# A change to a kernel

A Trainium2 kernel in raw Bass. Each change is traced through the code before it is run; then its result is given, and at the end why.

## The inputs

From the reference program:

~~~python
kernel_name = 'mk_conv_seq_d2_conv_nhwc256_r2_12be40'
~~~

The reference program's inputs, by name, type and shape:

~~~text
x: float32 [16, 32, 32, 128]
L0_conv_w_perc: float32 [384, 1, 3, 3]
L0_conv_b_perc: float32 [384]
L0_conv_w_up1: float32 [256, 384, 1, 1]
L0_conv_b_up1: float32 [256]
L0_conv_w_up2: float32 [128, 256, 1, 1]
L0_conv_b_up2: float32 [128]
L0_conv_w_qkv: float32 [384, 128]
L0_conv_b_qkv: float32 [384]
L1_conv_gamma: float32 [128]
L1_conv_beta: float32 [128]
L1_conv_Wq: float32 [128, 128]
L1_conv_bq: float32 [128]
L1_conv_Wk: float32 [128, 128]
L1_conv_bk: float32 [128]
L1_conv_Wv: float32 [128, 128]
L1_conv_bv: float32 [128]
L1_conv_Wp: float32 [128, 128]
L1_conv_bp: float32 [128]
~~~

## The kernel

This version passes the check below. Parts that the changes do not touch are left out, as marked.

~~~python
from contextlib import ExitStack
import concourse.bass as bass
from concourse import mybir
F32 = mybir.dt.float32
F32R = mybir.dt.float32r
ALU = mybir.AluOpType
ACT = mybir.ActivationFunctionType
AX = mybir.AxisListType
B, H, W, C = 16, 32, 32, 128
PIX = H * W
TILES = PIX // 128
HALF = PIX // 2
ROWS = H // 2
HP, WP = H + 2, W + 2
QUADS = H // 4
NT = 6
WINO = (1, 2, 3, 4, 0, 5)
WIN = 6 * WP
D = 2 * C
GROUP = C // 8
EPS = 1e-3
SCALE = float(C) ** -0.5
MASKED = -1e30
CONST_W = 128 + WIN + 128
class Count:
    def __init__(self, handle, per_image, unit=1):
        self.handle, self.per_image, self.unit = handle, per_image, unit
    def after(self, n, e):
        value = n * (self.per_image * self.unit) + (e + 1) * self.unit
        return self.handle, max(value, 0) if isinstance(value, int) else value
# ... lines 31 to 42 left out
LAST_BANK_OF = {(u, e): bank for u, e, bank in LAST_PLAN}
STAGE_OF = dict(xt=0, conv=1, up2=1, q=1, k=1, v=1, av=2, at=2, gn=2, qq=2, kk=2, vv=2, xbt=3, pv=3, ft=3)
# ... lines 45 to 50 stand in the diff
        self.a, self.b, self.c, self.d = it, it + 1, it + 2, it + 3
        self.fixed = isinstance(it, int)
    def active(self, stage, back=0):
        if not self.fixed:
            return True
        return 0 <= self.it - back + 3 - stage < B
    def previous_user(self, user, e):
        plan = LAST_PLAN if is_last(self.it) else BANK_PLAN
        at = [(u, x) for u, x, _ in plan].index((user, e))
        return self.last_user(plan[at][2], [(u, x, b) for u, x, b in plan[:at]]) or (user, -1, 0)
    def last_user(self, bank, earlier_in_turn=()):
        before = [(u, x, 0) for u, x, b in earlier_in_turn if b == bank][::-1]
        whole = [(u, x) for u, x, b in BANK_PLAN if b == bank][::-1]
        for back in range(1, 5):
            before += [(u, x, back) for u, x in whole]
        for u, x, back in before:
            if self.active(STAGE_OF[u], back):
                return u, x, self.it - back + 3 - STAGE_OF[u]
        return None
def conv_seq_kernel(nc, ins, out):
    ctx = ExitStack()
    with ctx:
        def sb(name, shape, dt=F32):
            return ctx.enter_context(nc.sbuf_tensor(name, shape, dt))
        def count(name, per_image, unit=1):
            return Count(ctx.enter_context(nc.semaphore(name)), per_image, unit)
# ... lines 77 to 80 left out
        def placed(name, shape, offset, dt=F32):
            return nc.alloc_sbuf_tensor_at(name, shape, dt, offset=offset)
        const = sb("const", [128, CONST_W])
        ident, mask, group_avg = const[:, 0:128], const[:, 128:128 + WIN], const[:, 128 + WIN:CONST_W]
        minus_half = sb("minus_half", [128, 1])
        wperc = sb("wperc", [128, 3, 3, 3])
        wperc_g = sb("wperc_g", [128, 3, NT, 3])
        cols = sb("cols", [128, 24])
        b_perc, b_up1, b_up2, b_qkv = cols[:, 0:3], cols[:, 3:5], cols[:, 5:6], cols[:, 6:9]
        gamma, beta, bq1, bk1, bv1, bp1 = (cols[:, 9 + k:10 + k] for k in range(6))
        b_hid, bq0_s, bq1_s, b_tot = cols[:, 15:17], cols[:, 17:18], cols[:, 18:19], cols[:, 19:20]
        bv0_row = sb("bv0_row", [128, 128])
        wc_hi, wc_lo = (sb(f"wc_{p}", [128, NT, 3, D], F32R) for p in ("hi", "lo"))
        w2_hi, w2_lo = (sb(f"w2_{p}", [128, 2, 128], F32R) for p in ("hi", "lo"))
        w0_hi, w0_lo = (sb(f"w0_{p}", [128, 3, 128], F32R) for p in ("hi", "lo"))
        w1_hi, w1_lo = (sb(f"w1_{p}", [128, 3, 128], F32R) for p in ("hi", "lo"))
        x_in = sb("x_in", [128, TILES, 128])
        xp = sb("xp", [128, HP, WP])
        t_hi = sb("t_hi", [128, NT, QUADS, WP], F32R)
        t_at = region("t_mem", NT * QUADS * WP)
        t_f = placed("t_f", [128, NT, QUADS, WP], t_at)
        t_lo = placed("t_lo", [128, NT, QUADS, WP], t_at, F32R)
# ... lines 103 to 108 left out
        h_hi, h_lo = (sb(f"h_{p}", [128, HALF], F32R) for p in ("hi", "lo"))
        q_hi, q_lo = (sb(f"q_{p}", [128, PIX], F32R) for p in ("hi", "lo"))
        kp_hi, kp_lo = (sb(f"kp_{p}", [128, HP, WP], F32R) for p in ("hi", "lo"))
        v_full = sb("v_full", [128, 4, 128])
        v_hl = sb("v_hl", [128, TILES, 2, 128], F32R)
        v_halo = sb("v_halo", [128, TILES // 2, 2, 128], F32R)
# ... lines 115 to 120 left out
        pn_halo = sb("pn_halo", [128, 384])
# ... lines 122 to 129 left out
        neg_var, var_eps, rstd, gn_a, gn_nb = (gn[:, k:k + 1] for k in range(5))
        xn_hi, xn_lo = placed("xn_hi", [128, PIX], pt_at, F32R), placed("xn_lo", [128, PIX], p_at, F32R)
        qq_hi, qq_lo = (sb(f"qq_{p}", [128, PIX], F32R) for p in ("hi", "lo"))
        kk_hi, kk_lo = (sb(f"kk_{p}", [128, PIX], F32R) for p in ("hi", "lo"))
        vv_hi, vv_lo = (sb(f"vv_{p}", [128, TILES, 128], F32R) for p in ("hi", "lo"))
# ... lines 135 to 138 left out
        et_at = region("et_mem", 2 * TILES * HALF)
        et_hi, et_lo = (placed(f"et_{p}", [128, TILES, HALF], et_at + 4 * TILES * HALF * k, F32R)
# ... lines 141 to 146 stand in the diff
        ps_s = ctx.enter_context(nc.psum_tensor("ps_s", [128, PIX], F32))
        ps_t = ctx.enter_context(nc.psum_tensor("ps_t", [128, PIX], F32))
        work_all = ctx.enter_context(nc.psum_tensor("work", [128, 4 * HALF], F32))
        work = [work_all[:, k * HALF:(k + 1) * HALF] for k in range(4)]
        def bank(user, idx, n=None):
# ... lines 152 to 157 left out
        pe = {u: count(f"pe_{u}", k) for u, k in dict(
            xt=2, conv=6, up2=2, q=2, k=2, v=2, av=4, at=4, gn=1, qq=2, kk=2, vv=2, xbt=2, pv=4,
# ... lines 160 to 180 left out
        kk_hi_ready, kk_lo_ready = count("kk_hi_ready", 2), count("kk_lo_ready", 2)
        vv_hi_ready, vv_lo_ready = count("vv_hi_ready", 2), count("vv_lo_ready", 2)
        r_tok_ready = count("r_tok_ready", 2)
# ... lines 184 to 197 stand in the diff
        FREED_BY["as"] = masked_ready
        def bank_free(turn, user, idx):
            return read_by(*turn.previous_user(user, idx))
# ... lines 201 to 208 left out
        x_view = ins["x"].rearrange("b (t r) w c -> (r w) (b t) c", r=4)
        out_view = out.rearrange("b (t r) w c -> (r w) (b t) c", r=4)
# ... lines 211 to 220 stand in the diff
            with eng.Fori(1, B - 3) as i:
                turn_program(Turn(i))
            for it in (B - 3, B - 2, B - 1):
                turn_program(Turn(it))
        @block.sync
# ... lines 226 to 238 stand in the diff
                    sp.wait_ge(*o_ready.after(a, 0))
                    sp.dma_start(out_view[:, bass.ds(a * TILES, 4), :], o_sb[:, :, :]).then_inc(stored.handle, 16)
# ... lines 241 to 262 left out
        def _(te):
# ... lines 264 to 268 left out
            def xt(turn, k):
                n = turn.d
                te.wait_ge(*x_loaded.after(n, 0))
                te.wait_ge(*bank_free(turn, "xt", k))
                for t in range(4):
                    mm = te.transpose(bank("xt", k)[:, t * 128:(t + 1) * 128], x_in[:, 4 * k + t, :], ident)
                mm.then_inc(pe["xt"].handle, 1)
            def conv(turn, k):
                n, i = turn.c, WINO[k]
# ... lines 278 to 285 stand in the diff
                        xs = [t[:, k, :, dx:dx + W] for t in (t_hi, t_lo)]
                        ws = [wc[:, k, dx, m * 128:(m + 1) * 128] for wc in (wc_hi, wc_lo)]
                        mm = mm3(dst, ws, xs, dx == 0, dx == 2)
                mm.then_inc(pe["conv"].handle, 1)
            def up2(turn, half):
                n = turn.c
# ... lines 292 to 298 stand in the diff
                mm.then_inc(pe["up2"].handle, 1)
# ... lines 300 to 313 stand in the diff
                mm.then_inc(pe[user].handle, 1)
            def q(turn, half):
                project(turn, "q", half, turn.c, h_lo_ready, (w0_hi[:, 0], w0_lo[:, 0]), (h_hi, h_lo))
# ... lines 317 to 320 left out
            def local_scores(turn, j):
# ... lines 322 to 325 left out
                for u in range(2):
                    t = 2 * j + u
                    dst = bank("as", j)[:, u * WIN:(u + 1) * WIN]
                    qs = [x[:, t * 128:(t + 1) * 128] for x in (q_hi, q_lo)]
                    ks = [x[:, 4 * t:4 * t + 6, :].rearrange("p r w -> p (r w)") for x in (kp_hi, kp_lo)]
                    mm = mm3(dst, qs, ks)
                mm.then_inc(pe["as"].handle, 1)
            def local_probs_t(turn, j):
# ... lines 334 to 338 left out
                for u in range(2):
                    mm = te.transpose(bank("at", j)[:, (2 + u) * 128:(3 + u) * 128],
                                      pn_halo[:, u * 128:(u + 1) * 128], ident)
                mm.then_inc(pe["at"].handle, 1)
            def local_values(turn, j):
# ... lines 344 to 349 left out
                for u in range(2):
                    t = 2 * j + u
                    mm = mm3(bank("av", j)[:, u * 128:(u + 1) * 128], (v_hl[:, t, 0, :], v_hl[:, t, 1, :]),
                             (pt_hi[:, u, :], pt_lo[:, u, :]), False, u == 1)
                mm.then_inc(pe["av"].handle, 1)
# ... lines 355 to 360 stand in the diff
            def qq(turn, half):
                project(turn, "qq", half, turn.b, xn_lo_ready, (w1_hi[:, 0], w1_lo[:, 0]), (xn_hi, xn_lo))
            def kk(turn, half):
                project(turn, "kk", half, turn.b, xn_lo_ready, (w1_hi[:, 1], w1_lo[:, 1]), (xn_hi, xn_lo))
            def vv(turn, half):
                project_pixels(turn, "vv", half, turn.b, xn_lo_ready, (w1_hi[:, 2], w1_lo[:, 2]), (xn_hi, xn_lo))
            def residual_t(turn, half):
# ... lines 368 to 370 left out
                for t in range(4):
                    pix = slice((4 * half + t) * 128, (4 * half + t + 1) * 128)
                    mm = te.transpose(bank("xbt", half, n)[:, t * 128:(t + 1) * 128], y[:, pix], ident)
                mm.then_inc(pe["xbt"].handle, 1)
            def scores(n, t):
# ... lines 376 to 384 left out
                for half in range(2):
                    keys = slice(half * HALF, (half + 1) * HALF)
                    mm = mm3(score_tile(n, t)[:, keys], [x[:, t * 128:(t + 1) * 128] for x in (qq_hi, qq_lo)],
                             [x[:, keys] for x in (kk_hi, kk_lo)])
                mm.then_inc(pe["s"].handle, 1)
            def probs_t(n, t):
                te.wait_ge(*e_ready.after(n, t))
                te.wait_ge(*et_lo_ready.after(n, t - 1))
                for kt in range(TILES):
                    mm = te.transpose(ps_t[:, kt * 128:(kt + 1) * 128], e[:, kt * 128:(kt + 1) * 128], ident)
                mm.then_inc(pe["t"].handle, 1)
            def values(turn, j):
# ... lines 397 to 400 left out
                for kt in range(TILES):
                    mm = mm3(bank("pv", j, n)[:, 0:256], (vv_hi[:, kt, :], vv_lo[:, kt, :]),
                             (et_hi[:, kt, cols_], et_lo[:, kt, cols_]), kt == 0, kt == TILES - 1)
                mm.then_inc(pe["pv"].handle, 1)
            def final_t(turn, half):
                n = turn.a
                te.wait_ge(*a_t_ready.after(n, 2 * half + 1))
                te.wait_ge(*bank_free(turn, "ft", half))
# ... lines 409 to 437 stand in the diff
                if p3:
# ... lines 439 to 533 left out
            run_turns(te, turn_program)
        @block.scalar
# ... lines 536 to 541 stand in the diff
                act.activation(inside(xp, k), bank("xt", k)[:, :].rearrange("p (r w) -> p r w", r=ROWS), ACT.Copy) \
                   .then_inc(xp_ready.handle, 1)
            def t_hi_part(n, k):
                two = slice(2 * k, 2 * k + 2)
                act.wait_ge(*(t_ready.after(n, k - 1) if k else t_one_ready.after(n, 0)))
                act.wait_ge(*pe["conv"].after(n - 1, 2 * k + 1))
                act.activation(t_hi[:, two, :, 1:1 + W], t_f[:, two, :, 1:1 + W], ACT.Copy).then_inc(t_hi_ready.handle, 1)
            def take(n, k, row):
                act.wait_ge(*pe["conv"].after(n, k))
                act.wait_ge(*g_lo_ready.after(n - 1, 3))
                act.activation(u[:, :, :, row, :], bank("conv", k)[:, :]
                               .rearrange("p (m r w) -> p m r w", m=2, r=QUADS), ACT.Copy).then_inc(taken.handle, 1)
            def u_half(k):
                return u[:, k % 2, (k // 2) * 4:(k // 2) * 4 + 4].rearrange("p g r w -> p (g r w)")
            def gelu(n, k, fixed):
# ... lines 557 to 563 stand in the diff
                act.wait_ge(*pe["up2"].after(n, k // 2 - 1))
                act.activation(g_hi[:, k % 2, :], u_half(k), ACT.Copy).then_inc(g_hi_ready.handle, 1)
            def h_hi_half(n, k):
# ... lines 567 to 569 left out
                act.activation(h_hi[:, :], h[:, cols_], ACT.Copy).then_inc(h_hi_ready.handle, 1)
# ... lines 571 to 638 left out
            def a_t_part(n, j):
                act.wait_ge(*pe["pv"].after(n, j))
# ... lines 641 to 673 stand in the diff
                if p3:
                    residual(a, 0)
# ... lines 676 to 771 left out
        def _(pool):
            def minus(dst, full, hi):
                return pool.tensor_tensor(dst, full, hi, ALU.subtract)
            def differences(n):
                pool.wait_ge(*xp_ready.after(n, 1))
                for r in (1, 2, 0, 3):
                    ins_ = pool.tensor_tensor(d2[:, r], xp[:, r + 2:r + 31:4, 1:1 + W], xp[:, r:r + 29:4, 1:1 + W],
                                              ALU.subtract)
                    if r in (2, 3):
                        ins_.then_inc(d_ready.handle, 1)
            def transform(n):
                pool.wait_ge(*t_mid_ready.after(n, 0))
                pool.wait_ge(*pe["conv"].after(n - 1, 5))
                pool.tensor_tensor(t_f[:, 0, :, 1:1 + W], d4[:, 1], d4[:, 0], ALU.add)
                pool.tensor_tensor(t_f[:, 1, :, 1:1 + W], d4[:, 1], d4[:, 0], ALU.subtract).then_inc(t_one_ready.handle, 1)
            def t_lo_part(n, k):
                two = slice(2 * k, 2 * k + 2)
                pool.wait_ge(*t_hi_ready.after(n, k))
                minus(t_lo[:, two, :, 1:1 + W], t_f[:, two, :, 1:1 + W], t_hi[:, two, :, 1:1 + W].bitcast(F32)) \
                    .then_inc(t_lo_ready.handle, 1)
# ... lines 792 to 796 left out
            def h_lo_half(n, k):
                cols_ = slice(k * HALF, (k + 1) * HALF)
                pool.wait_ge(*h_hi_ready.after(n, k))
                minus(h_lo[:, :], h[:, cols_], h_hi[:, :].bitcast(F32)).then_inc(h_lo_ready.handle, 1)
# ... lines 801 to 804 left out
            def inverse_deviation(n):
                pool.wait_ge(*gn_step.after(n, 4))
                pool.tensor_tensor(rstd, var_eps, minus_half[:, :], ALU.pow).then_inc(rstd_ready.handle, 1)
            def xn_lo_half(n, k):
# ... lines 809 to 833 stand in the diff
                if p1:
# ... lines 835 to 858 left out
        def _(dve):
            def transform_even(n):
                dve.wait_ge(*xp_ready.after(n, 1))
                dve.scalar_tensor_tensor(d4[:, 0], xp[:, 1:30:4, 1:1 + W], -4.0, xp[:, 3:32:4, 1:1 + W],
                                         ALU.mult, ALU.add)
                dve.scalar_tensor_tensor(d4[:, 1], xp[:, 2:31:4, 1:1 + W], -4.0, xp[:, 4:33:4, 1:1 + W],
                                         ALU.mult, ALU.add).then_inc(t_mid_ready.handle, 1)
            def transform_two(n):
                dve.wait_ge(*d_ready.after(n, 0))
                dve.wait_ge(*pe["conv"].after(n - 1, 5))
                for k, two in ((2, 2.0), (3, -2.0)):
                    ins_ = dve.scalar_tensor_tensor(t_f[:, k, :, 1:1 + W], d2[:, 1], two, d2[:, 2], ALU.mult, ALU.add)
                ins_.then_inc(t_ready.handle, 1)
            def transform_ends(n):
                dve.wait_ge(*d_ready.after(n, 1))
                for k in range(2):
                    ins_ = dve.scalar_tensor_tensor(t_f[:, 4 + k, :, 1:1 + W], d2[:, k], -4.0, d2[:, 2 + k],
                                                    ALU.mult, ALU.add)
                ins_.then_inc(t_ready.handle, 1)
            own = ctx.enter_context(nc.semaphore("set_own"))
            done = [0]
            def step(ins_):
# ... lines 881 to 905 stand in the diff
                row = u[:, :, :, difference_row, :]
                dve.wait_ge(*pe["conv"].after(n, k))
                dve.wait_ge(*taken.after(n, k // 2))
                dve.tensor_tensor(u[:, :, :, sum_row, :], row, product(k), ALU.add).then_inc(u_step.handle, 1)
                dve.tensor_tensor(row, row, product(k), ALU.subtract).then_inc(u_step.handle, 1)
            def combine(n, row, factor, other, last):
                dve.wait_ge(*u_step.after(n, last))
                dve.scalar_tensor_tensor(u[:, :, :, row, :], u[:, :, :, other, :], factor, u[:, :, :, row, :],
                                         ALU.mult, ALU.add).then_inc(u_step.handle, 1)
            def combine_own(n, row, factor, other, last):
                dve.wait_ge(*u_step.after(n, last))
# ... lines 917 to 924 stand in the diff
                   .then_inc(u_step.handle, 1)
            def h_half(n, k):
# ... lines 927 to 940 left out
            def k_lo_half(n, k):
                inside = (slice(None), slice(1 + k * ROWS, 1 + (k + 1) * ROWS), slice(1, 1 + W))
                dve.wait_ge(*k_hi_ready.after(n, k))
                biased_lo(kp_lo[inside], bank("k", k)[:, :].rearrange("p (r w) -> p r w", r=ROWS),
                          b_qkv[:, 1:2], kp_hi[inside].bitcast(F32)).then_inc(k_lo_ready.handle, 1)
            def v_half(n, k):
                dve.wait_ge(*pe["v"].after(n, k))
                dve.wait_ge(*v_lo_ready.after(n, k - 1))
                dve.tensor_tensor(v_full[:, :, :], bank("v", k)[:, :].rearrange("p (t c) -> p t c", t=4),
                                  bv0_row[:, :].rearrange("p (a c) -> p a c", a=1).broadcast_to([128, 4, 128]),
# ... lines 951 to 956 stand in the diff
                                  mask.rearrange("p (a k) -> p a k", a=1).broadcast_to([128, 2, WIN]),
                                  ALU.add).then_inc(masked_ready.handle, 1)
# ... lines 959 to 964 left out
            def local_norm(n, j):
# ... lines 966 to 974 left out
                ins_ = dve.tensor_tensor(halo, pair[:, :, 0:6:5, 1:1 + W], rec.broadcast_to([128, 2, 2, W]), ALU.mult)
# ... lines 976 to 1026 left out
                dve.tensor_tensor(vv_lo[:, 4 * k:4 * k + 4, :], bank("vv", k)[:, :].rearrange("p (t c) -> p t c", t=4),
                                  vv_hi[:, 4 * k:4 * k + 4, :].bitcast(F32), ALU.subtract) \
# ... lines 1029 to 1034 left out
            def et_lo_tile(n, t):
                cols_ = slice((t % 4) * 128, (t % 4 + 1) * 128)
                dve.wait_ge(*et_hi_ready.after(n, t))
                dve.tensor_tensor(et_lo[:, :, cols_], ps_t[:, :].rearrange("p (k c) -> p k c", k=TILES),
                                  et_hi[:, :, cols_].bitcast(F32), ALU.subtract).then_inc(et_lo_ready.handle, 1)
            def output(n, k):
# ... lines 1041 to 1047 left out
                for t in range(4):
                    ins_ = dve.scalar_tensor_tensor(o_sb[:, t, :], bank("ft", k, n)[:, t * 128:(t + 1) * 128],
# ... lines 1050 to 1086 stand in the diff
                if p2:
                    local_mask(b, 0)
# ... lines 1089 to 1202 left out
    const = np.zeros((128, CONST_W), np.float32)
    const[:, 0:128] = np.eye(128)
    row, col = np.arange(128) // W, np.arange(128) % W
    key_row, key_col = np.arange(WIN) // WP, np.arange(WIN) % WP
    dy, dx = key_row[None] - row[:, None], key_col[None] - col[:, None]
# ... lines 1208 to 1212 left out
    cols = [np.asarray(inputs[name]).reshape(128, k) if name == "L0_conv_b_perc"
            else np.asarray(inputs[name]).reshape(k, 128).T for name, k in _COLS]
# ... lines 1215 to 1223 left out
~~~

## The check

Each version is built for the chip and then run in the instruction-level simulator with its race detector on. The run must end, and the outputs must be finite and agree with the reference within bounds. A version can fail by a data race, a semaphore race, a deadlock, NaN or inf, wrong values, a read of memory that it has not written, or a refusal by the build. The simulator fills memory that was never written with NaN and refuses most reads of bytes that still belong to an earlier tile.

## Change 1, to the kernel above

~~~diff
--- before.py
+++ after.py
@@ -45,6 +45,8 @@
 STAGE_OF["as"] = 2
 def is_last(n):
     return isinstance(n, int) and n == B - 1
+def is_first(n):
+    return isinstance(n, int) and n == 0
 class Turn:
     def __init__(self, it):
         self.it = it
@@ -141,6 +143,7 @@
                         for k, p in enumerate(("hi", "lo")))
         wc_f = placed("wc_f", [128, NT, 3, D], et_at)
         w_up1_t = placed("w_up1_t", [128, 3, D], et_at + 4 * NT * 3 * D)[:, :, :]
+        diag = placed("diag", [128, 2, 3, 3, 128], et_at + 4 * (NT + 1) * 3 * D)
         r_tok = sb("r_tok", [128, TILES, 128])
         a_t = sb("a_t", [128, HALF])
         o_sb = sb("o_sb", [128, 4, 128])
@@ -184,14 +187,20 @@
         max1_ready, e_ready, et_hi_ready, et_lo_ready = (
             count("max1_ready", 8), count("e_ready", 8), count("et_hi_ready", 8), count("et_lo_ready", 8))
         a_t_ready, rec1_ready, o_ready = count("a_t_ready", 4), count("rec1_ready", 2), count("o_ready", 2)
-        loads_first = ctx.enter_context(nc.semaphore("loads_first"))
-        loads = ctx.enter_context(nc.semaphore("loads"))
-        set_pe = ctx.enter_context(nc.semaphore("set_pe"))
-        set_dve = ctx.enter_context(nc.semaphore("set_dve"))
-        set_act = ctx.enter_context(nc.semaphore("set_act"))
-        set_pool = ctx.enter_context(nc.semaphore("set_pool"))
-        set_first = ctx.enter_context(nc.semaphore("set_first"))
-        set_wc = ctx.enter_context(nc.semaphore("set_wc"))
+        ident_loaded, taps_loaded, cols_loaded, up1_loaded, const_loaded, loads = (
+            count(name, 1, 16) for name in ("ident_loaded", "taps_loaded", "cols_loaded", "up1_loaded", "const_loaded", "loads"))
+        up1_turned, up1_ready, diag_ready, fold_ready = (
+            count("up1_turned", 1), count("up1_ready", 1), count("diag_ready", 2), count("fold_ready", 2))
+        taps_ready = count("taps_ready", 2)
+        first_ready, chunk_ready, wc_hi_ready, wc_lo_ready = (
+            count("first_ready", 12), count("chunk_ready", 12), count("wc_hi_ready", NT), count("wc_lo_ready", NT))
+        turned, wv_ready, made, zeroed, scaled = (
+            count("turned", 1), count("wv_ready", 1), count("made", 1), count("zeroed", 1), count("scaled", 1))
+        w2_hi_ready, w2_ready, w0_hi_ready, w0_ready = (
+            count("w2_hi_ready", 1), count("w2_ready", 1), count("w0_hi_ready", 1), count("w0_ready", 1))
+        w1_hi_ready, w1_ready, w1v_hi_ready, w1v_ready, biases_ready = (
+            count("w1_hi_ready", 1), count("w1_ready", 1), count("w1v_hi_ready", 1), count("w1v_ready", 1),
+            count("biases_ready", 1))
         FREED_BY = dict(xt=xp_ready, conv=u_step, up2=h_ready, q=q_lo_ready, k=k_lo_ready, v=v_ready,
                         at=pt_lo_ready, av=y_ready, gn=gn_step, qq=qq_lo_ready, kk=kk_lo_ready,
                         vv=vv_lo_ready, xbt=r_tok_ready, pv=a_t_ready, ft=o_ready)
@@ -211,10 +220,11 @@
         w_up1 = e[:, 0:768].rearrange("p (m f) -> p m f", m=2)
         w_up2 = y[:, 0:256]
         w_qkv = y[:, 256:640].rearrange("p (m c) -> p m c", m=3)
-        wv_t, wvp = y[:, 640:768], y[:, 768:896]
+        wv_t = y[:, 640:768]
+        folded = (ps_t[:, 0:3 * D].rearrange("p (x d) -> p x d", x=3), ps_s[:, 0:3 * D].rearrange("p (x d) -> p x d", x=3))
         wl1 = r_tok[:, 0:4, :]
         block = ctx.enter_context(nc.Block())
-        N_LOADS_FIRST, N_LOADS = 4, 7
+        N_LOADS = 7
         def run_turns(eng, turn_program):
             for it in (-2, -1, 0):
                 turn_program(Turn(it))
@@ -226,13 +236,13 @@
         def _(sp):
             def load(dst, src, loaded):
                 sp.dma_start(dst, src).then_inc(loaded, 16)
-            load(w_up1, ins["L0_conv_w_up1"].rearrange("(m p) f a b -> p m (f a b)", m=2), loads_first)
+            load(w_up1, ins["L0_conv_w_up1"].rearrange("(m p) f a b -> p m (f a b)", m=2), up1_loaded.handle)
             load(x_in[:, :, :], x_view[:, 0:TILES, :], x_loaded.handle)
-            load(w_qkv, ins["L0_conv_w_qkv"].rearrange("(m p) c -> p m c", m=3), loads)
+            load(w_qkv, ins["L0_conv_w_qkv"].rearrange("(m p) c -> p m c", m=3), loads.handle)
             load(bv0_row[:, :], ins["L0_conv_b_qkv"][2 * C:3 * C].rearrange("(a c) -> a c", a=1)
-                 .broadcast_to([128, 128]), loads)
+                 .broadcast_to([128, 128]), loads.handle)
             for k, name in enumerate(("Wq", "Wk", "Wv", "Wp")):
-                load(wl1[:, k, :], ins[f"L1_conv_{name}"], loads)
+                load(wl1[:, k, :], ins[f"L1_conv_{name}"], loads.handle)
             def turn_program(turn):
                 a, c, d = turn.a, turn.c, turn.d
                 if turn.active(3):
@@ -278,8 +288,7 @@
                 te.wait_ge(*t_lo_ready.after(n, k // 2))
                 te.wait_ge(*bank_free(turn, "conv", k))
                 if turn.fixed and n == 0:
-                    te.wait_ge(set_act, 1 + 3 * (k + 1))
-                    te.wait_ge(set_pool, 1 + 3 * (k + 1))
+                    te.wait_ge(*wc_lo_ready.after(0, k))
                 for m in range(2):
                     dst = bank("conv", k)[:, m * 256:(m + 1) * 256].rearrange("p (r w) -> p r w", r=QUADS)
                     for dx in range(3):
@@ -292,7 +301,7 @@
                 te.wait_ge(*g_lo_ready.after(n, 2 * half + 1))
                 te.wait_ge(*bank_free(turn, "up2", half))
                 if turn.fixed and n == 0:
-                    te.wait_ge(set_dve, 4)
+                    te.wait_ge(*w2_ready.after(0, 0))
                 for m in range(2):
                     mm = mm3(bank("up2", half)[:, :], (w2_hi[:, m, :], w2_lo[:, m, :]),
                              (g_hi[:, m, :], g_lo[:, m, :]), m == 0, m == 1)
@@ -300,14 +309,20 @@
             def project(turn, user, half, n, ready, w_pair, x_pair):
                 te.wait_ge(*ready.after(n, half))
                 te.wait_ge(*bank_free(turn, user, half))
+                if turn.fixed and n == 0:
+                    te.wait_ge(*weights_of(user).after(0, 0))
                 at = pixels(user, half)
                 mm3(bank(user, half)[:, :], w_pair, [x[:, at:at + HALF] for x in x_pair]) \
                     .then_inc(pe[user].handle, 1)
+            def weights_of(user):
+                return w0_ready if user in ("q", "k", "v") else w1v_ready if user == "vv" else w1_ready
             def pixels(user, half):
                 return 0 if user in ("q", "k", "v") else half * HALF
             def project_pixels(turn, user, half, n, ready, w_pair, x_pair):
                 te.wait_ge(*ready.after(n, half))
                 te.wait_ge(*bank_free(turn, user, half))
+                if turn.fixed and n == 0:
+                    te.wait_ge(*weights_of(user).after(0, 0))
                 for t in range(4):
                     pix = slice(pixels(user, half) + t * 128, pixels(user, half) + (t + 1) * 128)
                     mm = mm3(bank(user, half)[:, t * 128:(t + 1) * 128], [x[:, pix] for x in x_pair], w_pair)
@@ -355,6 +370,8 @@
             def group_moments(turn):
                 n = turn.b
                 te.wait_ge(*gn_step.after(n, 1))
+                if is_first(n):
+                    te.wait_ge(*const_loaded.after(0, 0))
                 te.wait_ge(*bank_free(turn, "gn", 0))
                 te.matmul(bank("gn", 0)[:, 0:2], group_avg, moments[:, :], start=True, stop=True) \
                   .then_inc(pe["gn"].handle, 1)
@@ -409,29 +426,51 @@
                 for t in range(4):
                     mm = te.transpose(bank("ft", half, n)[:, t * 128:(t + 1) * 128], a_t[:, t * 128:(t + 1) * 128], ident)
                 mm.then_inc(pe["ft"].handle, 1)
-            te.wait_ge(loads_first, 16 * N_LOADS_FIRST)
-            for j in range(3):
+            def turn_up1():
+                te.wait_ge(*ident_loaded.after(0, 0))
+                te.wait_ge(*up1_loaded.after(0, 0))
+                for j in range(3):
+                    for m in range(2):
+                        dst = ps_s[:, (2 * j + m) * 128:(2 * j + m + 1) * 128]
+                        mm = te.transpose(dst, w_up1[:, m, j:3 * C:3], ident)
+                mm.then_inc(up1_turned.handle, 1)
+            def fold(k):
+                te.wait_ge(*up1_ready.after(0, 0))
+                te.wait_ge(*diag_ready.after(0, k))
+                for dx in range(3):
+                    for j in range(3):
+                        mm = te.matmul(folded[k][:, dx, :], diag[:, k, j, dx, :], w_up1_t[:, j, :],
+                                       start=(j == 0), stop=(j == 2))
+                mm.then_inc(fold_ready.handle, 1)
+            def turn_weights():
+                te.wait_ge(loads.handle, 16 * N_LOADS)
+                te.wait_ge(*wc_lo_ready.after(0, 0))
                 for m in range(2):
-                    dst = ps_s[:, (2 * j + m) * 128:(2 * j + m + 1) * 128]
-                    mm = te.transpose(dst, w_up1[:, m, j:3 * C:3], ident)
-            mm.then_inc(set_pe, 1)
-            xt(Turn(-3), 0)
-            xt(Turn(-3), 1)
-            te.wait_ge(loads, 16 * N_LOADS)
-            for m in range(2):
-                te.transpose(ps_t[:, m * 128:(m + 1) * 128], w_up2[:, m * 128:(m + 1) * 128], ident)
-            te.transpose(ps_t[:, 256:384], wl1[:, 2, :], ident).then_inc(set_pe, 1)
-            for m in range(3):
-                mm = te.transpose(ps_t[:, HALF + m * 128:HALF + (m + 1) * 128], w_qkv[:, m, :], ident)
-            mm.then_inc(set_pe, 1)
-            te.wait_ge(set_dve, 2)
-            te.matmul(ps_s[:, 0:128], wv_t, wl1[:, 3, :], start=True, stop=True)
-            te.matmul(ps_s[:, 128:129], wl1[:, 3, :], bv1, start=True, stop=True)
-            for m in range(2):
-                for j in range(3):
-                    mm = te.matmul(ps_s[:, 129 + m:130 + m], w_up1_t[:, j, m * 128:(m + 1) * 128],
-                                   b_perc[:, j:j + 1], start=(j == 0), stop=(j == 2))
-            mm.then_inc(set_pe, 1)
+                    te.transpose(ps_t[:, m * 128:(m + 1) * 128], w_up2[:, m * 128:(m + 1) * 128], ident)
+                te.transpose(ps_t[:, 256:384], wl1[:, 2, :], ident)
+                for m in range(3):
+                    mm = te.transpose(ps_t[:, HALF + m * 128:HALF + (m + 1) * 128], w_qkv[:, m, :], ident)
+                mm.then_inc(turned.handle, 1)
+            def make_weights():
+                te.wait_ge(*cols_loaded.after(0, 0))
+                te.wait_ge(*wc_lo_ready.after(0, 1))
+                te.wait_ge(*wv_ready.after(0, 0))
+                te.matmul(ps_s[:, 0:128], wv_t, wl1[:, 3, :], start=True, stop=True)
+                te.matmul(ps_s[:, 128:129], wl1[:, 3, :], bv1, start=True, stop=True)
+                for m in range(2):
+                    for j in range(3):
+                        mm = te.matmul(ps_s[:, 129 + m:130 + m], w_up1_t[:, j, m * 128:(m + 1) * 128],
+                                       b_perc[:, j:j + 1], start=(j == 0), stop=(j == 2))
+                mm.then_inc(made.handle, 1)
+            def turn_setup_program():
+                turn_up1()
+                xt(Turn(-3), 0)
+                xt(Turn(-3), 1)
+                fold(0)
+                fold(1)
+                turn_weights()
+                make_weights()
+            turn_setup_program()
             def turn_program(turn):
                 p0, p1, p2, p3 = (turn.active(k) for k in range(4))
                 a, b = turn.a, turn.b
@@ -536,6 +575,7 @@
         def _(act):
             def x_half(n, k):
                 act.wait_ge(*pe["xt"].after(n, k))
+                act.wait_ge(*zeroed.after(0, 0))
                 act.wait_ge(*d_ready.after(n - 1, 1))
                 act.wait_ge(*t_mid_ready.after(n - 1, 0))
                 act.wait_ge(*h_ready.after(n - 1, 1))
@@ -557,7 +597,7 @@
                 m = k % 2
                 act.wait_ge(*u_step.after(n, 9))
                 if fixed and n == 0:
-                    act.wait_ge(set_dve, 4)
+                    act.wait_ge(*biases_ready.after(0, 0))
                 act.activation(u_half(k), u_half(k), ACT.Gelu, bias=b_hid[:, m:m + 1]).then_inc(g_ready.handle, 1)
             def g_hi_part(n, k):
                 act.wait_ge(*g_ready.after(n, k))
@@ -641,33 +681,77 @@
                 act.wait_ge(*pe["ft"].after(n, j // 2 - 1))
                 act.activation(a_t[:, (j % 2) * 256:(j % 2 + 1) * 256], bank("pv", j, n)[:, 0:256], ACT.Copy) \
                    .then_inc(a_t_ready.handle, 1)
+            def scale_biases():
+                act.wait_ge(*cols_loaded.after(0, 0))
+                act.activation(bq0_s, b_qkv[:, 0:1], ACT.Copy, scale=SCALE)
+                act.activation(bq1_s, bq1, ACT.Copy, scale=SCALE).then_inc(scaled.handle, 1)
+            def take_up1():
+                act.wait_ge(*up1_turned.after(0, 0))
+                act.activation(w_up1_t, ps_s[:, 0:768].rearrange("p (j d) -> p j d", j=3), ACT.Copy) \
+                   .then_inc(up1_ready.handle, 1)
             def fold_first(k):
-                i, dx = WINO[k // 3], k % 3
-                act.activation(wc_f[:, k // 3, dx, :], w_up1_t[:, 0, :], ACT.Copy, scale=wperc_g[:, 0, i, dx:dx + 1]) \
-                   .then_inc(set_first, 1)
-            act.dma_start(const[:, :], ins["const"]).then_inc(loads_first, 16)
+                for dx in range(3):
+                    if dx == 0:
+                        act.wait_ge(*up1_ready.after(0, 0))
+                        act.wait_ge(*taps_ready.after(0, k // 4))
+                    act.activation(wc_f[:, k, dx, :], w_up1_t[:, 0, :], ACT.Copy,
+                                   scale=wperc_g[:, 0, WINO[k], dx:dx + 1]).then_inc(first_ready.handle, 1)
+            def wc_hi_unit(k):
+                if k < 2:
+                    act.wait_ge(*fold_ready.after(0, k))
+                    act.activation(wc_hi[:, k], folded[k], ACT.Copy).then_inc(wc_hi_ready.handle, 1)
+                else:
+                    act.wait_ge(*chunk_ready.after(0, 3 * (k - 2) + 2))
+                    act.activation(wc_hi[:, k], wc_f[:, k], ACT.Copy).then_inc(wc_hi_ready.handle, 1)
+            def take_wv():
+                act.wait_ge(*turned.after(0, 0))
+                act.activation(wv_t, ps_t[:, 256:384], ACT.Copy).then_inc(wv_ready.handle, 1)
+            def w2_hi_part():
+                act.wait_ge(*turned.after(0, 0))
+                act.activation(w2_hi[:, :, :], ps_t[:, 0:256].rearrange("p (m c) -> p m c", m=2), ACT.Copy) \
+                   .then_inc(w2_hi_ready.handle, 1)
+            def w0_hi_part():
+                act.wait_ge(*turned.after(0, 0))
+                act.activation(w0_hi[:, 0, :], ps_t[:, HALF:HALF + 128], ACT.Copy, scale=SCALE)
+                act.activation(w0_hi[:, 1:3, :], ps_t[:, HALF + 128:HALF + 384].rearrange("p (m c) -> p m c", m=2), ACT.Copy) \
+                   .then_inc(w0_hi_ready.handle, 1)
+            def w1_hi_part():
+                act.wait_ge(loads.handle, 16 * N_LOADS)
+                act.activation(w1_hi[:, 0, :], wl1[:, 0, :], ACT.Copy, scale=SCALE)
+                act.activation(w1_hi[:, 1, :], wl1[:, 1, :], ACT.Copy).then_inc(w1_hi_ready.handle, 1)
+            def w1v_hi_part():
+                act.wait_ge(*made.after(0, 0))
+                act.activation(w1_hi[:, 2, :], ps_s[:, 0:128], ACT.Copy).then_inc(w1v_hi_ready.handle, 1)
+            act.dma_start(const[:, 0:128], ins["const"][:, 0:128]).then_inc(ident_loaded.handle, 16)
             act.dma_start(wperc[:, :, :, :].rearrange("p j y x -> p (j y x)"),
-                          ins["L0_conv_w_perc"].rearrange("(c j) a y x -> c (j a y x)", j=3)).then_inc(loads_first, 16)
-            act.dma_start(cols[:, 0:15], ins["cols"]).then_inc(loads_first, 16)
-            act.dma_start(w_up2, ins["L0_conv_w_up2"].rearrange("p f a b -> p (f a b)")).then_inc(loads, 16)
-            act.wait_ge(loads_first, 16 * N_LOADS_FIRST)
-            act.activation(bq0_s, b_qkv[:, 0:1], ACT.Copy, scale=SCALE)
-            act.activation(bq1_s, bq1, ACT.Copy, scale=SCALE).then_inc(set_act, 1)
-            act.wait_ge(set_dve, 1)
-            for k in range(6):
-                fold_first(k)
-            act.wait_ge(set_pool, 1)
-            x_half(0, 0)
-            x_half(0, 1)
-            for k in range(3 * NT):
-                act.wait_ge(set_wc, k + 1)
-                act.activation(wc_hi[:, k // 3, k % 3, :], wc_f[:, k // 3, k % 3, :], ACT.Copy).then_inc(set_act, 1)
-                if k == 2:
-                    t_hi_part(0, 0)
-                if k in (5, 8):
-                    t_hi_part(0, k // 3)
-                if k + 6 < 3 * NT:
-                    fold_first(k + 6)
+                          ins["L0_conv_w_perc"].rearrange("(c j) a y x -> c (j a y x)", j=3)).then_inc(taps_loaded.handle, 16)
+            act.dma_start(cols[:, 0:15], ins["cols"]).then_inc(cols_loaded.handle, 16)
+            act.dma_start(w_up2, ins["L0_conv_w_up2"].rearrange("p f a b -> p (f a b)")).then_inc(loads.handle, 16)
+            act.dma_start(const[:, 128:CONST_W], ins["const"][:, 128:CONST_W]).then_inc(const_loaded.handle, 16)
+            def turn_setup_program():
+                take_up1()
+                fold_first(2)
+                fold_first(3)
+                x_half(0, 0)
+                x_half(0, 1)
+                wc_hi_unit(0)
+                t_hi_part(0, 0)
+                wc_hi_unit(1)
+                fold_first(4)
+                fold_first(5)
+                wc_hi_unit(2)
+                t_hi_part(0, 1)
+                wc_hi_unit(3)
+                t_hi_part(0, 2)
+                wc_hi_unit(4)
+                wc_hi_unit(5)
+                scale_biases()
+                take_wv()
+                w2_hi_part()
+                w0_hi_part()
+                w1_hi_part()
+                w1v_hi_part()
+            turn_setup_program()
             def turn_program(turn):
                 p0, p1, p2, p3 = (turn.active(k) for k in range(4))
                 a, b, c, d = turn.a, turn.b, turn.c, turn.d
@@ -809,25 +893,26 @@
                 cols_ = slice(k * HALF, (k + 1) * HALF)
                 pool.wait_ge(*xn_hi_ready.after(n, k))
                 minus(xn_lo[:, cols_], y[:, cols_], xn_hi[:, cols_].bitcast(F32)).then_inc(xn_lo_ready.handle, 1)
-            pool.memset(xp[:, :, :], 0.0).then_inc(set_pool, 1)
-            for t in (t_hi, t_lo):
-                for col in (0, WP - 1):
-                    pool.memset(t[:, :, :, col:col + 1].bitcast(F32), 0.0)
-            for t in (kp_hi, kp_lo):
-                pool.memset(t[:, :, :].bitcast(F32), 0.0)
-            pool.memset(v_halo[:, :, :, :].bitcast(F32), 0.0)
-            pool.memset(pn_halo[:, :], 0.0)
-            pool.memset(minus_half[:, :], -0.5)
-            differences(0)
-            transform(0)
-            for k in range(3 * NT):
-                pool.wait_ge(set_act, k + 2)
-                minus(wc_lo[:, k // 3, k % 3, :], wc_f[:, k // 3, k % 3, :], wc_hi[:, k // 3, k % 3, :].bitcast(F32)) \
-                    .then_inc(set_pool, 1)
-                if k == 2:
-                    t_lo_part(0, 0)
-                if k in (5, 8):
-                    t_lo_part(0, k // 3)
+            def clear_first():
+                pool.memset(xp[:, :, :], 0.0).then_inc(zeroed.handle, 1)
+                for t in (t_hi, t_lo):
+                    for col in (0, WP - 1):
+                        pool.memset(t[:, :, :, col:col + 1].bitcast(F32), 0.0)
+            def clear_second():
+                pool.memset(minus_half[:, :], -0.5)
+                pool.memset(pn_halo[:, :], 0.0)
+                pool.memset(v_halo[:, :, :, :].bitcast(F32), 0.0)
+                for t in (kp_hi, kp_lo):
+                    pool.memset(t[:, :, :].bitcast(F32), 0.0)
+            def turn_setup_program():
+                clear_first()
+                clear_second()
+                differences(0)
+                transform(0)
+                t_lo_part(0, 0)
+                t_lo_part(0, 1)
+                t_lo_part(0, 2)
+            turn_setup_program()
             def turn_program(turn):
                 p0, p1, p2, p3 = (turn.active(k) for k in range(4))
                 b, c, d = turn.b, turn.c, turn.d
@@ -881,25 +966,67 @@
                 ins_.then_inc(own, 1)
                 done[0] += 1
                 dve.wait_ge(own, done[0])
-            def split(hi, lo, full):
-                step(dve.tensor_copy(hi, full))
-                dve.tensor_tensor(lo, full, hi.bitcast(F32), ALU.subtract)
-            def other_weights():
-                split(w2_hi[:, :, :], w2_lo[:, :, :], ps_t[:, 0:256].rearrange("p (m c) -> p m c", m=2))
-                dve.wait_ge(set_pe, 3)
-                step(dve.tensor_copy(w_qkv, ps_t[:, HALF:HALF + 384].rearrange("p (m c) -> p m c", m=3)))
-                step(dve.tensor_scalar(w_qkv[:, 0, :], w_qkv[:, 0, :], SCALE, None, ALU.mult))
-                split(w0_hi[:, :, :], w0_lo[:, :, :], w_qkv)
-                step(dve.tensor_scalar(wl1[:, 0, :], wl1[:, 0, :], SCALE, None, ALU.mult))
-                split(w1_hi[:, 0:2, :], w1_lo[:, 0:2, :], wl1[:, 0:2, :])
-                dve.wait_ge(set_pe, 4)
-                step(dve.tensor_copy(wvp, ps_s[:, 0:128]))
-                split(w1_hi[:, 2, :], w1_lo[:, 2, :], wvp)
+            def taps_middle():
+                top, mid, low = (wperc[:, :, k, :] for k in range(3))
+                g0, g1, g2 = (wperc_g[:, :, k, :] for k in range(3))
+                dve.wait_ge(*taps_loaded.after(0, 0))
+                step(dve.tensor_tensor(g0, top, low, ALU.add))
+                step(dve.tensor_tensor(g1, g0, mid, ALU.add))
+                step(dve.tensor_tensor(g2, g0, mid, ALU.subtract))
+                step(dve.tensor_scalar(wperc_g[:, :, 1:3, :], wperc_g[:, :, 1:3, :], -1.0 / 6, None, ALU.mult))
+            def taps_outer():
+                top, mid, low = (wperc[:, :, k, :] for k in range(3))
+                g0, g3, g4, g5 = (wperc_g[:, :, k, :] for k in (0, 3, 4, 5))
+                step(dve.scalar_tensor_tensor(g5, low, 4.0, top, ALU.mult, ALU.add))
+                step(dve.scalar_tensor_tensor(g3, mid, 2.0, g5, ALU.mult, ALU.add))
+                step(dve.scalar_tensor_tensor(g4, mid, -2.0, g5, ALU.mult, ALU.add))
+                dve.tensor_scalar(wperc_g[:, :, 3:5, :], wperc_g[:, :, 3:5, :], 1.0 / 24, None, ALU.mult) \
+                   .then_inc(taps_ready.handle, 1)
+                step(dve.tensor_scalar(g0, top, 0.25, None, ALU.mult))
+                dve.tensor_copy(g5, low).then_inc(taps_ready.handle, 1)
+            def diagonal(k):
+                taps = wperc_g[:, :, 1 + k, :].rearrange("p j (x a) -> p j x a", a=1).broadcast_to([128, 3, 3, 128])
+                dve.wait_ge(*ident_loaded.after(0, 0))
+                dve.tensor_tensor(diag[:, k], ident.rearrange("p (a b c) -> p a b c", a=1, b=1).broadcast_to([128, 3, 3, 128]),
+                                  taps, ALU.mult).then_inc(diag_ready.handle, 1)
+            def fold_rest(k):
+                for dx in range(3):
+                    acc = wc_f[:, k, dx, :]
+                    dve.wait_ge(*taps_ready.after(0, k // 4))
+                    dve.wait_ge(*first_ready.after(0, 3 * (k - 2) + dx))
+                    step(dve.scalar_tensor_tensor(acc, w_up1_t[:, 1, :], wperc_g[:, 1, WINO[k], dx:dx + 1], acc,
+                                                  ALU.mult, ALU.add))
+                    dve.scalar_tensor_tensor(acc, w_up1_t[:, 2, :], wperc_g[:, 2, WINO[k], dx:dx + 1], acc,
+                                             ALU.mult, ALU.add).then_inc(chunk_ready.handle, 1)
+            def wc_lo_unit(k):
+                dve.wait_ge(*wc_hi_ready.after(0, k))
+                dve.tensor_tensor(wc_lo[:, k], folded[k] if k < 2 else wc_f[:, k], wc_hi[:, k].bitcast(F32), ALU.subtract) \
+                   .then_inc(wc_lo_ready.handle, 1)
+            def w2_lo_part():
+                dve.wait_ge(*w2_hi_ready.after(0, 0))
+                dve.wait_ge(*wv_ready.after(0, 0))
+                dve.tensor_tensor(w2_lo[:, :, :], ps_t[:, 0:256].rearrange("p (m c) -> p m c", m=2),
+                                  w2_hi[:, :, :].bitcast(F32), ALU.subtract).then_inc(w2_ready.handle, 1)
+            def w0_lo_part():
+                dve.wait_ge(*w0_hi_ready.after(0, 0))
+                dve.scalar_tensor_tensor(w0_lo[:, 0, :], ps_t[:, HALF:HALF + 128], SCALE, w0_hi[:, 0, :].bitcast(F32),
+                                         ALU.mult, ALU.subtract)
+                dve.tensor_tensor(w0_lo[:, 1:3, :], ps_t[:, HALF + 128:HALF + 384].rearrange("p (m c) -> p m c", m=2),
+                                  w0_hi[:, 1:3, :].bitcast(F32), ALU.subtract).then_inc(w0_ready.handle, 1)
+            def w1_lo_part():
+                dve.wait_ge(*w1_hi_ready.after(0, 0))
+                dve.scalar_tensor_tensor(w1_lo[:, 0, :], wl1[:, 0, :], SCALE, w1_hi[:, 0, :].bitcast(F32),
+                                         ALU.mult, ALU.subtract)
+                dve.tensor_tensor(w1_lo[:, 1, :], wl1[:, 1, :], w1_hi[:, 1, :].bitcast(F32), ALU.subtract) \
+                   .then_inc(w1_ready.handle, 1)
+            def w1v_lo_part():
+                dve.wait_ge(*w1v_hi_ready.after(0, 0))
+                dve.tensor_tensor(w1_lo[:, 2, :], ps_s[:, 0:128], w1_hi[:, 2, :].bitcast(F32), ALU.subtract) \
+                   .then_inc(w1v_ready.handle, 1)
+            def biases():
+                dve.wait_ge(*w1v_hi_ready.after(0, 0))
                 dve.tensor_tensor(b_tot, ps_s[:, 128:129], bp1, ALU.add)
-                dve.tensor_tensor(b_hid, ps_s[:, 129:131], b_up1, ALU.add).then_inc(set_dve, 1)
-                dve.wait_ge(set_dve, 3)
-                dve.wait_ge(set_act, 1)
-                dve.memset(neg_var, 0.0).then_inc(set_dve, 1)
+                dve.tensor_tensor(b_hid, ps_s[:, 129:131], b_up1, ALU.add).then_inc(biases_ready.handle, 1)
             def product(k):
                 return bank("conv", k)[:, :].rearrange("p (m r w) -> p m r w", m=2, r=QUADS)
             def sum_and_difference(n, k, sum_row, difference_row):
@@ -917,8 +1044,6 @@
                 dve.scalar_tensor_tensor(u[:, :, :, row, :], u[:, :, :, row, :], factor, u[:, :, :, other, :],
                                          ALU.mult, ALU.add).then_inc(u_step.handle, 1)
             def end_row(n, k, row, last, fixed):
-                if fixed and n == 0 and k == 5:
-                    other_weights()
                 dve.wait_ge(*pe["conv"].after(n, k))
                 dve.wait_ge(*u_step.after(n, last))
                 dve.tensor_tensor(u[:, :, :, row, :], u[:, :, :, row, :], product(k), ALU.add) \
@@ -951,6 +1076,8 @@
                                   ALU.add).then_inc(v_ready.handle, 1)
             def local_mask(n, j):
                 dve.wait_ge(*pe["as"].after(n, j))
+                if is_first(n):
+                    dve.wait_ge(*const_loaded.after(0, 0))
                 dve.wait_ge(*p0n_ready.after(n, j - 2))
                 dve.tensor_tensor(p0[:, 2 * (j % 2):2 * (j % 2) + 2].rearrange("p u r w -> p u (r w)"),
                                   bank("as", j)[:, 0:2 * WIN].rearrange("p (u k) -> p u k", u=2),
@@ -1050,37 +1177,30 @@
                                                     rec1[:, 4 * k + t:4 * k + t + 1], r_tok[:, 4 * k + t, :],
                                                     ALU.mult, ALU.add)
                 ins_.then_inc(o_ready.handle, 1)
-            dve.wait_ge(loads_first, 16 * N_LOADS_FIRST)
-            top, mid, low = (wperc[:, :, k, :] for k in range(3))
-            g0, g1, g2, g3, g4, g5 = (wperc_g[:, :, k, :] for k in range(NT))
-            step(dve.tensor_tensor(g0, top, low, ALU.add))
-            step(dve.tensor_tensor(g1, g0, mid, ALU.add))
-            step(dve.tensor_tensor(g2, g0, mid, ALU.subtract))
-            step(dve.tensor_scalar(wperc_g[:, :, 1:3, :], wperc_g[:, :, 1:3, :], -1.0 / 6, None, ALU.mult))
-            step(dve.scalar_tensor_tensor(g5, low, 4.0, top, ALU.mult, ALU.add))
-            step(dve.scalar_tensor_tensor(g3, mid, 2.0, g5, ALU.mult, ALU.add))
-            step(dve.scalar_tensor_tensor(g4, mid, -2.0, g5, ALU.mult, ALU.add))
-            step(dve.tensor_scalar(wperc_g[:, :, 3:5, :], wperc_g[:, :, 3:5, :], 1.0 / 24, None, ALU.mult))
-            step(dve.tensor_scalar(g0, top, 0.25, None, ALU.mult))
-            step(dve.tensor_copy(g5, low))
-            dve.wait_ge(set_pe, 1)
-            dve.tensor_copy(w_up1_t, ps_s[:, 0:768].rearrange("p (j d) -> p j d", j=3)).then_inc(set_dve, 1)
-            dve.wait_ge(set_pe, 2)
-            dve.tensor_copy(wv_t, ps_t[:, 256:384]).then_inc(set_dve, 1)
-            dve.wait_ge(set_dve, 2)
-            for k in range(3 * NT):
-                i, dx = WINO[k // 3], k % 3
-                acc = wc_f[:, k // 3, dx, :]
-                dve.wait_ge(set_first, k + 1)
-                step(dve.scalar_tensor_tensor(acc, w_up1_t[:, 1, :], wperc_g[:, 1, i, dx:dx + 1], acc, ALU.mult, ALU.add))
-                dve.scalar_tensor_tensor(acc, w_up1_t[:, 2, :], wperc_g[:, 2, i, dx:dx + 1], acc, ALU.mult, ALU.add) \
-                   .then_inc(set_wc, 1)
-                if k == 2:
-                    transform_even(0)
-                if k == 5:
-                    transform_two(0)
-                if k == 8:
-                    transform_ends(0)
+            def turn_setup_program():
+                taps_middle()
+                diagonal(0)
+                diagonal(1)
+                taps_outer()
+                fold_rest(2)
+                transform_even(0)
+                wc_lo_unit(0)
+                fold_rest(3)
+                transform_two(0)
+                wc_lo_unit(1)
+                wc_lo_unit(2)
+                wc_lo_unit(3)
+                fold_rest(4)
+                transform_ends(0)
+                fold_rest(5)
+                wc_lo_unit(4)
+                wc_lo_unit(5)
+                w2_lo_part()
+                w0_lo_part()
+                biases()
+                w1_lo_part()
+                w1v_lo_part()
+            turn_setup_program()
             def turn_program(turn):
                 p0, p1, p2, p3 = (turn.active(k) for k in range(4))
                 a, b, c, d = turn.a, turn.b, turn.c, turn.d
~~~

### Trace

1. Hunks in order.
- `is_first`, a helper.
- `diag` placed in the `et_at` region.
- Eight setup semaphores replaced by `Count`s; `wvp` removed; `folded` views `ps_t[:, 0:768]` and `ps_s[:, 0:768]`.
- SP: loads signal `up1_loaded` and `loads`.
- PE: `conv`, `up2`, `project`, `project_pixels` and `group_moments` get new first-image waits; setup becomes `turn_up1`, `xt`, `fold`, `turn_weights`, `make_weights`.
- ACT: `x_half` waits `zeroed`, `gelu` waits `biases_ready`; `const` DMA is split in two; setup takes over PSUM evacuations.
- Pool: `wc_lo` work leaves, memsets are reordered.
- DVE: taps, `diagonal`, `fold_rest`, low parts and `biases`; `local_mask` waits `const_loaded`; `other_weights` and `memset(neg_var)` go.

2. Does `diag` fit? The region is 2*8*512 = 8192 words. `wc_f` takes 6*3*256 = 4608 and `w_up1_t` 768, ending at word 5376. The offset 4*7*3*256 = 21504 bytes is word 5376. `diag` takes 2*3*3*128 = 2304, ending at 7680. It fits without overlap.

3. Are the `fold` outputs legal? `folded[k][:, dx, :]` covers columns 0:256, 256:512, 512:768: two in the first bank, one in the second, none crossing. Each `dx` group runs j = 0, 1, 2 with start at j=0 and ends before the next starts. The Trainium skill's PSUM page says a first matmul clears bits over the bank, not data, so the finished dx=0 sum survives dx=1's start. The result is the diagonal of `wperc_g[:, j, 1+k, dx]` times `w_up1_t[:, j, :]`, summed over j. WINO[0], WINO[1] = 1, 2 equal 1+k, so it is the same fold as the removed vector chain. `diagonal` has shapes [128,3,3,128] on both operands, j then x, as indexed.

4. Who protects `ps_s` and `ps_t`? `turn_up1` writes `ps_s`; `take_up1` reads it after `up1_turned` 1; `fold(1)` rewrites `ps_s` only after `up1_ready` 1. `fold(0)` fills unused `ps_t`. ACT `wc_hi_unit(0)` reads after `fold_ready` 1, DVE `wc_lo_unit(0)` after `wc_hi_ready` 1, and `turn_weights` overwrites `ps_t` after `wc_lo_ready` 1. `make_weights` overwrites `ps_s` after `wc_lo_ready` 2, which follows both readers of unit 1.

5. Do ACT and DVE meet in one bank? In `ps_t` bank 0, ACT reads 256:384 then 0:256; DVE `w2_lo_part` waits `w2_hi_ready` and `wv_ready`. Meanwhile ACT's `w0_hi_part` is in bank 1, and DVE enters that after `w0_hi_ready`. In `ps_s`, `biases` and `w1v_lo_part` wait `w1v_hi_ready`, after ACT's last setup read there. Later overwrites of these banks follow `w2_ready`, `w0_ready` and `w1v_ready`, which PE waits on in `up2`, `q` and `vv` of image 0. No pair is left unordered.

6. Taps. `taps_middle` waits on `own` after each write, so `diagonal` reads settled rows 1, 2. `taps_ready` 1 comes with the scaling of rows 3, 4; 2 comes after row 0's `step` and the copy to row 5. Consumers use k//4: k=2,3 (WINO 3,4) wait 1; k=4,5 (WINO 0,5) wait 2. ACT may read row 3 or 4 while DVE writes 0 or 5; those are different bytes. `fold_rest` waits `taps_ready` even for DVE's own data.

7. Counts. `first_ready` rises 3 per `fold_first(2..5)`; `fold_rest(2)`, dx=0 waits 1, `fold_rest(3)`, dx=2 waits 6, `fold_rest(5)`, dx=2 waits 12. `chunk_ready` for `wc_hi_unit(2)` is 3, for 5 it is 12. `wc_hi_ready` and `wc_lo_ready` rise in unit order 0 to 5 on one engine each. `loads`: `w_up2`, `w_qkv`, `bv0_row` and four weights make 7, wait 112.

8. Can the setup streams block each other? PE reaches `fold(0)` once `take_up1` and `diagonal(0)` are done. ACT `fold_first(2)` and `(3)` need `taps_ready` 1, which DVE gives before its first wait on ACT. `x_half` needs `xt` and `zeroed`, neither dependent on ACT. DVE `fold_rest(2)` needs 3 firsts, then `transform_even` needs `xp_ready` 2. ACT `t_hi_part(0, 0)` needs Pool's `transform`, which needs `t_mid_ready` from that same `transform_even`, not blocked by ACT's later work.

9. Middle and end. ACT `t_hi_part(0, 1)` needs `transform_two`, preceded on DVE by `wc_lo_unit(0)` and `fold_rest(3)`, both fed. `t_hi_part(0, 2)` needs `transform_ends`, preceded by `wc_lo_unit(1..3)` and `fold_rest(4)`; ACT issues `wc_hi_unit(3)` and `fold_first(4)` earlier. `wc_hi_unit(5)` needs `fold_rest(5)`, already unblocked. Then `turned` (needing only `wc_lo_ready` 1 and loads), `wv_ready`, `made`, `w1v_hi_ready`, `biases` follow in a chain without a cycle.

10. Removed blanket waits. DVE lost `loads_first`: its `cols` reads in `biases` follow `w1v_hi_ready`, after ACT and PE waited `cols_loaded`. `mask` and `group_avg` get `const_loaded`, which a single DMA raises to 16. `ident` is awaited in `turn_up1` and `diagonal`. `bv0_row` reaches `v_half` through PE's `loads` wait. `wl1` in `w1_lo_part` follows ACT's `loads` wait.

11. `scaled` is never awaited: is `bq0_s` safe? Its use in the q projection follows `pe["q"]`, hence `w0_ready`, hence ACT's `w0_hi_ready`, issued after `scale_biases`. The PSUM page calls ScalarE's queue strict FIFO with increments at completion, so the chain covers ACT and DVE readers.

12. The memset of `neg_var` carried `set_dve`. Whether it is also a needed initial value rests on left-out normalisation lines; the name and the `gn_step` sequence suggest a computed value. Pool memsets of `kp`, `v_halo`, `pn_halo` precede Pool's `t_lo_ready` increments, which gate `conv`, so later writers follow them. The border columns of `t_hi`, `t_lo` are covered likewise. `xp` is covered by `zeroed`.

13. Operands: `w0_lo_part` computes PSUM*SCALE minus the hi part, with one PSUM input; `w1_lo_part` uses two SBUF inputs from partition 0. ACT's copy with a [128,1] scale was already in use. The scaled hi and lo use the same SCALE, so their sum is the scaled weight.

14. Forecast: nothing found fails. The riskiest new access is PE overwriting the shared `ps_t` after the fold, closed by `te.wait_ge(*wc_lo_ready.after(0, 0))`. What remains uncertain is left-out lines, and a pass is expected.

Verdict before the run: it passes the check (chance of passing: 83 in 100).

### Result

The version passed the check.

## Why change 1 passed

A near version failed with a data race:

~~~text
PsumBankConflict: PSUM bank conflict (core 0): Activation READ(ps_s) and the earlier DVE READ(ps_s) both use PSUM bank 0, partitions 0-31, and nothing orders them: the earlier instruction is DVE instruction #53 and engine Activation is only synchronized with DVE instructions through #46.
Prior Instruction I-5039 : DVE TensorTensor out=[dt.float32@cols_set+15:[[24, 128], [1, 2]]] in=[dt.float32@ps_s_set+129:[[1024, 128], [1, 2]], dt.float32@cols_set+3:[[24, 128], [1, 2]]] op=AluOpType.add  update:S[biases_ready]++1
[cut]
~~~

From that version to this one:

~~~diff
--- before.py
+++ after.py
@@ -46,4 +46,6 @@
 def is_last(n):
     return isinstance(n, int) and n == B - 1
+def is_first(n):
+    return isinstance(n, int) and n == 0
 class Turn:
     def __init__(self, it):
@@ -369,4 +371,6 @@
                 n = turn.b
                 te.wait_ge(*gn_step.after(n, 1))
+                if is_first(n):
+                    te.wait_ge(*const_loaded.after(0, 0))
                 te.wait_ge(*bank_free(turn, "gn", 0))
                 te.matmul(bank("gn", 0)[:, 0:2], group_avg, moments[:, :], start=True, stop=True) \
@@ -1001,4 +1005,5 @@
             def w2_lo_part():
                 dve.wait_ge(*w2_hi_ready.after(0, 0))
+                dve.wait_ge(*wv_ready.after(0, 0))
                 dve.tensor_tensor(w2_lo[:, :, :], ps_t[:, 0:256].rearrange("p (m c) -> p m c", m=2),
                                   w2_hi[:, :, :].bitcast(F32), ALU.subtract).then_inc(w2_ready.handle, 1)
@@ -1020,5 +1025,5 @@
                    .then_inc(w1v_ready.handle, 1)
             def biases():
-                dve.wait_ge(*made.after(0, 0))
+                dve.wait_ge(*w1v_hi_ready.after(0, 0))
                 dve.tensor_tensor(b_tot, ps_s[:, 128:129], bp1, ALU.add)
                 dve.tensor_tensor(b_hid, ps_s[:, 129:131], b_up1, ALU.add).then_inc(biases_ready.handle, 1)
@@ -1072,4 +1077,6 @@
             def local_mask(n, j):
                 dve.wait_ge(*pe["as"].after(n, j))
+                if is_first(n):
+                    dve.wait_ge(*const_loaded.after(0, 0))
                 dve.wait_ge(*p0n_ready.after(n, j - 2))
                 dve.tensor_tensor(p0[:, 2 * (j % 2):2 * (j % 2) + 2].rearrange("p u r w -> p u (r w)"),
~~~

The easiest place to break is bank 0 of `ps_s` after `make_weights`. ACT's `w1v_hi_part` reads `ps_s[:, 0:128]`; DVE's `biases` reads columns 128 and 129:131. The columns are disjoint, but all lie in one 512-column fp32 bank, on the same partitions. In the near version both sides waited only on `made`, so either could run beside the other.

The message names this pair's DVE side. Its `TensorTensor` reads `ps_s_set+129`, writes `cols_set+15` and raises `biases_ready`, which is the `b_hid` add. It says ACT is synchronized with DVE only through #46, while the add is #53. The printed part does not show the ACT instruction. Of ACT's setup reads of `ps_s`, `take_up1` and `wc_hi_unit(1)` come before `made`, which leaves `w1v_hi_part`.

Here `biases` opens with `dve.wait_ge(*w1v_hi_ready.after(0, 0))`. ACT raises that count on the read itself, so DVE enters the bank after ACT has finished. `w1v_lo_part` has the same wait.

The deciding rule comes from the message and from the Trainium skill's PSUM page: two engines may not be in one bank and quadrant together, reads against reads and disjoint columns included. That page measured ScalarE-read with VectorE-read raising the collision on trn2. The near version on a chip: not run.

The trace in hindsight. The forecast was right. Step 5 decided it: it asked whether ACT and DVE meet in one bank and closed `ps_s` with `w1v_hi_ready`, the wait that the near version's `biases` lacked. Step 14 ranked the PE overwrite of `ps_t` as riskiest, though the near run broke in `ps_s`.

Step 8 is false in "neither dependent on ACT": `xt` follows `turn_up1`, whose `ident_loaded` is raised by an ACT-issued DMA. The same slip is in "before its first wait on ACT": DVE has by then waited on `taps_loaded` and `ident_loaded`, which ACT-issued DMAs raise. Those DMAs are issued before ACT's first wait, so no cycle arises.

Step 12 guessed about `neg_var`; the pass shows that the lost memset was not needed in the simulator. Step 5's "later overwrites" leaned on the left-out `score_tile` and PE turn order.

To carry over. When setup work is split over ACT and DVE, check every pair of PSUM reads by bank and quadrant, not by columns. Two readers of one bank and quadrant on different engines, released by the same PE count, still need a wait between them.
